# Finer staging ring for the phase-one x gathers, with reworked pacing on the Pool queue, a later load of the wide indices and later zero pads

A Trainium2 kernel in raw Bass, reviewed for correctness before it was run.

## The reference

~~~python
import numpy as np
import jax
import jax.numpy as jnp
def _softmax(x, axis=-1):
    return jax.nn.softmax(x, axis=axis)
def _gelu(x):
    return jax.nn.gelu(x, approximate=True)
def _silu(x):
    return jax.nn.silu(x)
def _sigmoid(x):
    return jax.nn.sigmoid(x)
def _layernorm(x, axis=-1, eps=1e-05):
    m = jnp.mean(x, axis=axis, keepdims=True)
    v = jnp.var(x, axis=axis, keepdims=True)
    return (x - m) / jnp.sqrt(v + eps)
def _scatter_add(tgt, idx, src, axis=0):
    return tgt.at[idx].add(src)
def _segment_sum(src, seg, n):
    return jax.ops.segment_sum(src, seg, n)
kernel_name = 'mk_gnn_ffn_d1_gnn_r8_ab3d14'
def setup_inputs(seed: int=0):
    np.random.seed(seed)
    _w = jnp.asarray
    def _rec_inputs():
        import jax
        import jax.numpy as jnp
        _gk = jax.random.key(seed)
        x = -0.0003713 + 1 * jax.random.normal(jax.random.fold_in(_gk, 1), (12500, 256), jnp.float32)
        _s = jax.random.randint(jax.random.fold_in(_gk, 2), (100000,), 0, 12500, jnp.int32)
        _d = jax.random.randint(jax.random.fold_in(_gk, 3), (100000,), 0, 12500, jnp.int32)
        _loop = jnp.arange(12500, dtype=jnp.int32)
        src = jnp.concatenate([_s, _d, _loop])
        dst = jnp.concatenate([_d, _s, _loop])
        _o = jnp.argsort(dst, stable=True)
        src = src[_o]
        dst = dst[_o]
        return (x, src, dst)
    x, src, dst = _rec_inputs()
    def _L0_gnn_setup():
        import jax, jax.numpy as jnp
        import numpy as np
        N, F_IN, H, C = (6250, 256, 4, 64)
        E = 100000
        NEG_SLOPE = 0.2
        LN_EPS = 1e-05
        key = jax.random.key(seed)
        ks = jax.random.split(key, 8)
        x = jax.random.normal(ks[0], (N, F_IN), dtype=jnp.float32)
        edge_index = jax.random.randint(ks[1], (2, E), 0, N, dtype=jnp.int32)
        W = jax.random.normal(ks[2], (F_IN, H * C), dtype=jnp.float32) * (1.0 / np.sqrt(F_IN))
        att_src = jax.random.normal(ks[3], (H, C), dtype=jnp.float32) * (1.0 / np.sqrt(C))
        att_dst = jax.random.normal(ks[4], (H, C), dtype=jnp.float32) * (1.0 / np.sqrt(C))
        bias = jnp.zeros((H * C,), dtype=jnp.float32)
        ln_gamma = jnp.ones((H * C,), dtype=jnp.float32)
        ln_beta = jnp.zeros((H * C,), dtype=jnp.float32)
        return {'x': x, 'edge_index': edge_index, 'W': W, 'att_src': att_src, 'att_dst': att_dst, 'bias': bias, 'ln_gamma': ln_gamma, 'ln_beta': ln_beta}
    _L0_gnn_all = _L0_gnn_setup()
    _L0_gnn_in = {k: v for k, v in _L0_gnn_all.items() if k in ('W', 'att_src', 'att_dst', 'bias', 'ln_gamma', 'ln_beta')}
    del _L0_gnn_all
    def _L0_ffn_setup():
        import math
        import jax, jax.numpy as jnp
        import numpy as np
        CAPACITY_FACTOR = 1.25
        TOP_K = 2
        LN_EPS = 1e-05
        def _layer_norm(x, gamma, beta):
            mu = jnp.mean(x, axis=-1, keepdims=True)
            var = jnp.var(x, axis=-1, keepdims=True)
            return (x - mu) * jax.lax.rsqrt(var + LN_EPS) * gamma + beta
        key = jax.random.key(seed)
        ks = jax.random.split(key, 4)
        B, S, D, F, E = (8, 512, 256, 512, 8)
        x = jax.random.normal(ks[0], (B, S, D), dtype=jnp.float32)
        Wr = jax.random.normal(ks[1], (D, E), dtype=jnp.float32) / np.sqrt(D)
        br = jnp.zeros((E,), jnp.float32)
        W1 = jax.random.normal(ks[2], (E, D, F), dtype=jnp.float32) / np.sqrt(D)
        b1 = jnp.zeros((E, F), jnp.float32)
        W2 = jax.random.normal(ks[3], (E, F, D), dtype=jnp.float32) / np.sqrt(F)
        b2 = jnp.zeros((E, D), jnp.float32)
        gamma = jnp.ones((D,), jnp.float32)
        beta = jnp.zeros((D,), jnp.float32)
        return {'x': x, 'Wr': Wr, 'br': br, 'W1': W1, 'b1': b1, 'W2': W2, 'b2': b2, 'gamma': gamma, 'beta': beta}
    _L0_ffn_all = _L0_ffn_setup()
    _L0_ffn_in = {k: v for k, v in _L0_ffn_all.items() if k in ('Wr', 'br', 'W1', 'b1', 'W2', 'b2', 'gamma', 'beta')}
    del _L0_ffn_all
    return {'x': x, 'src': src, 'dst': dst, 'L0_gnn_W': _L0_gnn_in['W'], 'L0_gnn_att_src': _L0_gnn_in['att_src'], 'L0_gnn_att_dst': _L0_gnn_in['att_dst'], 'L0_gnn_bias': _L0_gnn_in['bias'], 'L0_gnn_ln_gamma': _L0_gnn_in['ln_gamma'], 'L0_gnn_ln_beta': _L0_gnn_in['ln_beta'], 'L0_ffn_Wr': _L0_ffn_in['Wr'], 'L0_ffn_br': _L0_ffn_in['br'], 'L0_ffn_W1': _L0_ffn_in['W1'], 'L0_ffn_b1': _L0_ffn_in['b1'], 'L0_ffn_W2': _L0_ffn_in['W2'], 'L0_ffn_b2': _L0_ffn_in['b2'], 'L0_ffn_gamma': _L0_ffn_in['gamma'], 'L0_ffn_beta': _L0_ffn_in['beta']}
def reference(x, src, dst, L0_gnn_W, L0_gnn_att_src, L0_gnn_att_dst, L0_gnn_bias, L0_gnn_ln_gamma, L0_gnn_ln_beta, L0_ffn_Wr, L0_ffn_br, L0_ffn_W1, L0_ffn_b1, L0_ffn_W2, L0_ffn_b2, L0_ffn_gamma, L0_ffn_beta):
    import jax
    import jax.numpy as jnp
    def _L0_gnn_ref(x, edge_index, W, att_src, att_dst, bias, ln_gamma, ln_beta):
        import jax, jax.numpy as jnp
        import numpy as np
        N, F_IN, H, C = (6250, 256, 4, 64)
        E = 100000
        NEG_SLOPE = 0.2
        LN_EPS = 1e-05
        n = x.shape[0]
        loops = jnp.arange(n, dtype=edge_index.dtype)
        src = jnp.concatenate([edge_index[0], loops])
        dst = jnp.concatenate([edge_index[1], loops])
        h = (x @ W).reshape(n, H, C)
        a_src = jnp.einsum('nhc,hc->nh', h, att_src)
        a_dst = jnp.einsum('nhc,hc->nh', h, att_dst)
        alpha = a_src[src] + a_dst[dst]
        alpha = jax.nn.leaky_relu(alpha, NEG_SLOPE)
        amax = jax.ops.segment_max(alpha, dst, num_segments=n)
        alpha = jnp.exp(alpha - amax[dst])
        asum = jax.ops.segment_sum(alpha, dst, num_segments=n)
        alpha = alpha / (asum[dst] + 1e-16)
        msg = alpha[:, :, None] * h[src]
        out = jax.ops.segment_sum(msg, dst, num_segments=n)
        out = out.reshape(n, H * C) + bias
        mu = out.mean(axis=-1, keepdims=True)
        var = out.var(axis=-1, keepdims=True)
        out = (out - mu) * jax.lax.rsqrt(var + LN_EPS) * ln_gamma + ln_beta
        return jax.nn.relu(out)
    def _L0_ffn_ref(x, Wr, br, W1, b1, W2, b2, gamma, beta):
        import math
        import jax, jax.numpy as jnp
        import numpy as np
        CAPACITY_FACTOR = 1.25
        TOP_K = 2
        LN_EPS = 1e-05
        def _layer_norm(x, gamma, beta):
            mu = jnp.mean(x, axis=-1, keepdims=True)
            var = jnp.var(x, axis=-1, keepdims=True)
            return (x - mu) * jax.lax.rsqrt(var + LN_EPS) * gamma + beta
        B, S, D = x.shape
        E = Wr.shape[1]
        N = B * S
        K = TOP_K
        logits = jnp.mean(x, axis=1) @ Wr + br
        routing_weights = jax.nn.softmax(logits, axis=-1)
        capacity = float(math.ceil(N * CAPACITY_FACTOR / E))
        expected_loads = routing_weights.sum(axis=0) * (N / B)
        scale = jnp.where(expected_loads > capacity, capacity / expected_loads, 1.0)
        routing_weights = jax.nn.softmax(routing_weights * scale, axis=-1)
        rw_tok = jnp.broadcast_to(routing_weights[:, None, :], (B, S, E)).reshape(N, E)
        top_w, top_i = jax.lax.top_k(rw_tok, K)
        top_w = jax.nn.softmax(top_w, axis=-1)
        xf = x.reshape(N, D)
        h = jax.nn.gelu(jnp.einsum('nd,edf->enf', xf, W1) + b1[:, None, :], approximate=False)
        y = jnp.einsum('enf,efd->end', h, W2) + b2[:, None, :]
        w_dense = jnp.zeros((N, E), x.dtype).at[jnp.arange(N)[:, None], top_i].add(top_w)
        out = jnp.einsum('ne,end->nd', w_dense, y).reshape(B, S, D)
        out = _layer_norm(out + x, gamma, beta)
        return out
    edge_index = jnp.stack([src, dst])
    x = x + _L0_gnn_ref(_layernorm(x, axis=-1), edge_index, L0_gnn_W, L0_gnn_att_src, L0_gnn_att_dst, L0_gnn_bias, L0_gnn_ln_gamma, L0_gnn_ln_beta)
    x = x + _L0_ffn_ref(_layernorm(x, axis=-1)[None], L0_ffn_Wr, L0_ffn_br, L0_ffn_W1, L0_ffn_b1, L0_ffn_W2, L0_ffn_b2, L0_ffn_gamma, L0_ffn_beta)[0]
    return x
_drawn_inputs = setup_inputs
def setup_inputs(seed=0):
    import zlib
    import numpy as np
    out = dict(_drawn_inputs(seed))
    spreads = {'L0_gnn_bias': (0.0, 0.1),
     'L0_gnn_ln_gamma': (1.0, 0.2),
     'L0_gnn_ln_beta': (0.0, 0.1),
     'L0_ffn_br': (0.0, 0.8),
     'L0_ffn_b1': (0.0, 0.406),
     'L0_ffn_b2': (0.0, 0.277),
     'L0_ffn_gamma': (1.0, 0.2),
     'L0_ffn_beta': (0.0, 0.1)}
    factors = {}
    for name, (base, spread) in spreads.items():
        noise = np.random.default_rng([zlib.crc32(name.encode()), seed]).standard_normal(out[name].shape)
        drawn = base * np.exp(spread * noise) if base else spread * noise
        out[name] = jnp.asarray(drawn.astype(out[name].dtype))
    for name, factor in factors.items():
        out[name] = (out[name] * factor).astype(out[name].dtype)
    return out
~~~

## The kernel before

This version passed the check below.

Parts that the change does not touch are left out, as marked.

~~~python
from contextlib import ExitStack
import math
import concourse.bass as bass
from concourse import mybir
F32 = mybir.dt.float32
BF16 = mybir.dt.bfloat16
I16 = mybir.dt.int16
I32 = mybir.dt.int32
U32 = mybir.dt.uint32
ALU = mybir.AluOpType
ACT = mybir.ActivationFunctionType
X = mybir.AxisListType.X
P = 128
TILES = 14
EARLY = 10
ACT_TILES = 4
CHUNK = TILES * P
GATHERS = TILES - 1
WALK = 5
RING = 4
ROWS_RING = 4
PAIR_RING = 4
TOP16 = (1 << 15) - 1
NEG_SLOPE, LN_EPS, DEN_EPS = 0.2, 1e-5, 1e-16
ROOT_SEED = 1597463007.0
BIG = 1e30
CAPACITY_FACTOR = 1.25
GROUP = 512
def sure_rounds(chunks):
    return ((chunks | RING - 1) - 3) // RING
def sizes(N, E):
    chunks = -(-E // CHUNK)
# ... lines 33 to 36 left out
    groups = -(-N // GROUP)
    return chunks, steps, blocks, groups
class At:
    def __init__(self, k, mul, off):
        self.k, self.mul, self.off = k, mul, off
    def number(self, lead=0):
        return self.k * self.mul + (self.off + lead)
    def slot(self, lead=0, ring=None):
        return (self.off + lead) % (ring or self.mul)
    def landed(self, dmas, lead=0, ring=None):
        ring = ring or self.mul
        return self.k * (16 * dmas * (self.mul // ring)) + 16 * dmas * ((self.off + lead) // ring + 1)
class Ticks:
    def __init__(self, sem, names, back):
        self.sem, self.names, self.back, self.at = sem, names.split(), back, 0
        assert len(set(self.names)) == len(self.names)
    def mark(self, name, ins):
        assert self.names[self.at % len(self.names)] == name, (name, self.names[self.at % len(self.names)])
        self.at += 1
        ins.then_inc(self.sem, 1)
    def value(self, name, at, lead=0):
        n = len(self.names)
        return at.k * (n * at.mul) + ((at.off + lead + self.back) * n + self.names.index(name) + 1)
    def wait(self, eng, name, at, lead=0):
        eng.wait_ge(self.sem, self.value(name, at, lead))
# ... lines 62 to 67 left out
    def credit(self, eng, ahead=(), rounds=0):
        full = self.back - (rounds or bool(ahead))
        self.at = self.names.index(ahead[0]) if ahead else 0
        eng.sem_inc(self.sem, len(self.names) * full + self.at)
    def rest(self, eng, ahead, then=None):
        n, a = self.names.index(then[0]) if then else len(self.names), self.at
        assert self.names[a - len(ahead):a] == list(ahead)
        if a < n:
            eng.wait_ge(self.sem, len(self.names) * (self.back - 1) + a)
            eng.sem_inc(self.sem, n - a)
        self.at = n if then else 0
def build(nc, x, src_t, dst, W, att_src, att_dst, g_bias, g_gamma, g_beta, Wr, br, W1, b1, W2, b2,
          f_gamma, f_beta, out, N, E):
    D = x.shape[1]
    H, C = att_src.shape
    NE, _, F = W1.shape
    KD, KF = D // P, F // P
    chunks, STEPS, BLOCKS, GROUPS = sizes(N, E)
    SURE = sure_rounds(chunks)
    HC1 = H * (C + 1)
    ONE, AS, AD = HC1, HC1 + 1, HC1 + 1 + H
    TW = AD + H
    R5 = 1 + H
    SR = R5 * TILES
    SHIFT, HAS = HC1, HC1 + H
    AW = HAS + 1
    SCHED = 256
    assert N + 2 * P <= TOP16
    assert STEPS + 8 <= SCHED and SR <= P and D == H * C
    QB = GROUP // P
    PAIRS = BLOCKS // 2
    PAIR = 2 * P
    LOADED = PAIRS // PAIR_RING * PAIR_RING + 3
    SCHED_AT = (3 * PAIR_RING, 9 * PAIR_RING, 11 * PAIR_RING)
    assert PAIRS >= 12 * PAIR_RING and LOADED * 2 <= BLOCKS + ROWS_RING - 1
    QL = -(-(N - (GROUPS - 1) * GROUP) // P)
    XO_ROWS = (GROUPS + 1) * GROUP
    X_ROUNDS = (PAIRS - 5) // RING
    X_CHUNKS = X_ROUNDS * RING + 7
    assert 0 < X_ROUNDS < SURE and X_CHUNKS <= chunks and X_CHUNKS <= PAIRS + 2
    with ExitStack() as ctx:
        def sb(name, shape, dt=F32):
            return ctx.enter_context(nc.sbuf_tensor(name, shape, dt))
        def sem(name):
            return ctx.enter_context(nc.semaphore(name))
        bank = [ctx.enter_context(nc.psum_tensor(f"bank{i}", [P, 512], F32)) for i in range(8)]
        table = nc.dram_tensor("table", [BLOCKS * P, TW], F32, kind="Internal").ap()
        dst16 = nc.dram_tensor("dst16", [chunks * CHUNK], I16, kind="Internal").ap()
        x_src = nc.dram_tensor("x_src", [X_CHUNKS * P, D], F32, kind="Internal").ap()
        x_mid = nc.dram_tensor("x_mid", [XO_ROWS, D], F32, kind="Internal").ap()
# ... lines 118 to 121 left out
        eps = sb("eps", [P, 1])
        zeros = sb("zeros", [P, D])
        g_aff = sb("g_aff", [P, 3, D])
        f_aff = sb("f_aff", [P, 2, D])
# ... lines 126 to 131 left out
        gap = sb("gap", [1, 256], I32)
        lows = sb("lows", [1, 3, 256])
        s_both = sb("s_both", [P, 2, 256])
        s_cmp = sb("s_cmp", [P, 256])
        s_col = sb("s_col", [P, 2, 4])
        s_out = sb("s_out", [P, 2, 2])
        s_diag = sb("s_diag", [P, 2, 2, P])
        step_tab = sb("step_tab", [1, 2, SCHED], I32)
        w_tab = sb("w_tab", [P, SCHED])
        tot_i = sb("tot_i", [1, 2], I32)
        spare = sb("spare", [1, TILES], I32)
        turn = sb("turn", [1, 3])
        idx = [sb(f"idx{i}", [P, TILES], I32) for i in range(RING)]
        dst_s = sb("dst_s", [SR, 2, P], I16)
        dst_b = sb("dst_b", [P, 2, CHUNK], I16)
        tab_w = sb("tab_w", [P, RING, TW])
        x_w = sb("x_w", [P, RING, D])
        xe = sb("xe", [P, 2, D])
        xeT = sb("xeT", [P, KD, P])
        xst = sb("xst", [P, 6])
        xmv = sb("xmv", [P, 2])
        xln = sb("xln", [P, 2])
        rows = sb("rows", [P, RING, TILES, TW])
        msg = sb("msg", [P, 2, TILES, HC1])
        oh = sb("oh", [P, 2, TILES, P])
# ... lines 157 to 215 left out
        flat_msg = msg[:, :, :, :].rearrange("p a t c -> p (a t c)")
        flat_rows = rows[:, :, :, :].rearrange("p a t c -> p (a t c)")
        flat_oh = oh[:, :, :, :].rearrange("p a t n -> p (a t n)")
        def part(flat, at, *shape):
            names = "abcd"[:len(shape)]
            assert at + math.prod(shape) <= flat.shape[1]
            return flat[:, at:at + math.prod(shape)].rearrange(
                f"p ({' '.join(names)}) -> p {' '.join(names)}", **dict(zip(names, shape)))
        n_in, n_row, n_xT = PAIR_RING * 2 * D, PAIR_RING * 2 * TW, 4 * KD * P
        x_in = part(flat_msg, 0, PAIR_RING, 2, D)
        row_out = part(flat_msg, n_in, PAIR_RING, 2, TW)
        xT = part(flat_msg, n_in + n_row, 2, 2, KD, P)
        w_att = part(flat_msg, n_in + n_row + n_xT, KD, 2, D)
        hT = part(flat_msg, 0, 2 * KF, GROUP)
        fxn = part(flat_msg, 2 * TILES * HC1 - 2 * QB * D, 2, QB, D)
        assert 2 * TILES * HC1 - 2 * QB * D >= max(TILES * HC1, 2 * KF * GROUP)
        slot_size, n_w = TILES * TW, 2 * KD * F
        EP = chunks * TILES
        wide = flat_rows[:, 0:EP].bitcast(I32)
        x_idx = flat_oh[:, 0:X_CHUNKS * TILES].bitcast(I32)
        assert 2 * EP <= GATHERS * TW
        x_parts = [slice(i, min(i + GATHERS, X_CHUNKS)) for i in range(0, X_CHUNKS, GATHERS)]
        narrow = flat_rows[:, EP:2 * EP].bitcast(I16)[:, 0:EP]
        fx = part(flat_rows, 0, 3, QB, D)
        w1_sb = part(flat_rows, slot_size, 2, KD, F)
        w2_sb = part(flat_rows, slot_size + n_w, 2, KF, D)
        fo = part(flat_rows, slot_size + 2 * n_w, 2, QB, D)
        fxT = part(flat_rows, 3 * slot_size, 2, KD, GROUP)
        assert 3 * QB * D <= slot_size and slot_size + 2 * n_w + 2 * QB * D <= 3 * slot_size
        s_w = sem("s_w")
        s_att = sem("s_att")
        s_aff = sem("s_aff")
        s_x = [sem(f"s_x{i}") for i in range(PAIR_RING)]
        s_tab = [sem(f"s_tab{i}") for i in range(PAIR_RING)]
        s_pad = sem("s_pad")
        s_sched = sem("s_sched")
        s_wide = sem("s_wide")
        s_narrow = sem("s_narrow")
        s_dst16 = sem("s_dst16")
# ... lines 255 to 259 left out
        s_xidx = sem("s_xidx")
        s_xrow = [sem(f"s_xrow{i}") for i in range(RING - 1)]
        s_xsrc = [sem(f"s_xsrc{i}") for i in range(RING - 1)]
        s_xe = [sem(f"s_xe{i}") for i in range(2)]
        s_mid = sem("s_mid")
# ... lines 265 to 275 left out
        s_nested = sem("s_nested")
        s_granted = sem("s_granted")
        s_dve_held = sem("s_dve_held")
        s_sp_held = sem("s_sp_held")
# ... lines 280 to 283 left out
        MSGS = [f"msg{i}" for i in range((TILES - ACT_TILES) // 2)]
# ... lines 285 to 289 left out
        FIRST_ROW = 6
# ... lines 291 to 296 left out
        ROOT = "v vh seed sq0 t0 r0 sq1 t1 r1 sq2 t2 rstd".split()
        DVE3_A = ["st", "mv"] + ROOT + ["xn", "xT"]
        ROOT2 = [n + "'" for n in ROOT]
        HID = [f"h{i}" for i in range(2 * KF)]
# ... lines 301 to 319 left out
        N_ATT = 3
        N_WX = N_ATT + 1
        N_LOWS = N_WX + 9
        N_DIAG = N_LOWS + 1 + 2 * 9 + 4
        N_SETUP = N_DIAG + 2
        N_MEAN = N_SETUP + 1 + 2
        N_EXP = [N_MEAN + 4, N_MEAN + 13, N_MEAN + 20]
        N_TOP = N_EXP[2] + 3
        N_EXPERT = N_TOP + 5
        WTOP = 9
# ... lines 330 to 337 left out
        def hold(eng, counted):
            eng.sem_inc(counted, 1)
        def walk(eng, total, step, long=False, late=0):
            for j in range(-4, 2):
                step(At(0, RING, j), -j, 5)
# ... lines 343 to 353 left out
            with eng.If(total > SURE * RING + 3):
                with eng.Fori(SURE, (STEPS - 3) // RING, WALK) as far:
                    with eng.If(far * RING + 3 < total):
# ... lines 357 to 359 left out
                        hold(eng, s_nested)
        def among(lo, hi):
            return [lo <= lag <= hi for lag in (-2, -1, 0, 1, 2, 3, 4, 5)]
        def behind(total):
            return At(total // RING, RING, 2), At(total // RING, RING, 3)
        def each_pair(begin, end):
            return [At(p // PAIR_RING, PAIR_RING, p % PAIR_RING) for p in range(begin, end)]
        def stored_x(eng):
            for i in range(RING - 1):
                eng.wait_ge(s_xsrc[i], 16 * len(x_parts[i::RING - 1]))
                hold(eng, s_nested)
        def rows_landed(at, lead, hi):
            if hi > 2:
                return at.landed(GATHERS, lead)
            return at.landed(TILES, lead) - 16 * len(range(at.slot(lead), X_ROUNDS * RING + 5, RING))
        def steps_to_run(eng):
            eng.wait_ge(s_setup, N_SETUP)
            return eng.value_load(tot_i[0:1, 0:1], min_val=3, max_val=STEPS)
        @block.sync
        def _(sp):
            sp.dma_start(wx[:, :, 0:D], W.rearrange("(k p) n -> p k n", p=P)).then_inc(s_w, 16)
            def load_pair(at, lead):
                sp.dma_start(x_in[:, at.slot(lead), :, :],
                             x[bass.ds(at.number(lead) * PAIR, PAIR), :].rearrange("(p b) d -> p b d", b=2))\
                  .then_inc(s_x[at.slot(lead)], 16)
            for b in range(3):
                load_pair(At(0, PAIR_RING, 0), b)
            sp.wait_ge(s_setup, 1)
            sp.dma_start(first[:, 0:chunks],
                         dst[0:chunks * CHUNK].rearrange("(a c e) -> a c e", a=1, e=CHUNK)[:, :, 0],
                         allow_slow_non_contiguous=True).then_inc(s_sched, 16)
            for i, v in enumerate((g_bias, g_gamma, g_beta)):
                sp.dma_start(g_aff[:, i, :], row(v).to_broadcast([P, D])).then_inc(s_aff, 16)
            sp.dma_start(wr_sb[:, :, :], Wr.rearrange("(k p) e -> p k e", p=P)).then_inc(s_fwr, 16)
            sp.dma_start(rt[:, 0, :], row(br)).then_inc(s_fwr, 16)
            for i, v in enumerate((f_gamma, f_beta)):
                sp.dma_start(f_aff[:, i, :], row(v).to_broadcast([P, D])).then_inc(s_fwr, 16)
            sp.dma_start(wide, dst[0:P * EP].rearrange("(p e) -> p e", p=P)).then_inc(s_wide, 16)
            def pair(at, more):
                if more:
                    p1_pe.wait(sp, "T*", at, -2)
                    hold(sp, s_sp_held)
                    p1_dve.wait(sp, "stats*", at, -2)
                    hold(sp, s_sp_held)
                    load_pair(at, 3)
                p1_act.wait(sp, "lg1", at)
                hold(sp, s_sp_held)
                sp.dma_start(table[bass.ds(at.number() * PAIR, PAIR), :].rearrange("(p b) c -> p b c", b=2),
                             row_out[:, at.slot(), :, :]).then_inc(s_tab[at.slot()], 16)
            def pairs(begin, end):
                with sp.Fori(begin // PAIR_RING, end // PAIR_RING) as k:
                    for j in range(PAIR_RING):
                        pair(At(k, PAIR_RING, j), True)
            def load_edges(at):
                slot = at.slot(1)
                c = sp.value_load(step_tab[0:1, 1, bass.ds(at.number(5), 1)], min_val=0, max_val=chunks - 1)
                sp.dma_start(idx[slot][:, :], src_t[bass.ds(c * P, P), :]).then_inc(s_idx[slot], 16)
            def load_dst(slot, c):
                sp.dma_start(dst_s[:, slot, :], dst16.rearrange("(t o e) -> t o e", o=1, e=P)
                             [bass.ds(c * TILES, TILES), :, :].to_broadcast([TILES, R5, P])).then_inc(s_dst[slot], 16)
                sp.dma_start(dst_b[:, slot, :], dst16.rearrange("(a e) -> a e", e=CHUNK)
                             [bass.ds(c, 1), :].to_broadcast([P, CHUNK])).then_inc(s_dst[slot], 16)
            def load_window(at, lead):
                slot = at.slot(lead)
                w = sp.value_load(step_tab[0:1, 0, bass.ds(at.number(lead), 1)], min_val=0, max_val=N)
                sp.dma_start(tab_w[:, slot, :], table[bass.ds(w, P), :]).then_inc(s_win[slot], 16)
                sp.dma_start(x_w[:, slot, :], x[bass.ds(w, P), :]).then_inc(s_win[slot], 16)
            def load_x(slot, c):
                sp.dma_start(xe[:, slot, :], x_src[bass.ds(c * P, P), :]).then_inc(s_xe[slot], 16)
            def step(at, lo, hi):
                before, prev, own, ahead, far, to_row, to_turn, to_load = among(lo, hi)
                if to_load:
                    dve2.wait(sp, "xstat", at, -1)
                    hold(sp, s_sp_held)
                    pe2.wait(sp, "xT", at, -1)
                    hold(sp, s_sp_held)
                    load_x(at.slot(5, 2), sp.value_load(step_tab[0:1, 1, bass.ds(at.number(5), 1)],
                                                        min_val=0, max_val=X_CHUNKS - 1))
                if ahead:
                    sp.wait_ge(s_rows[at.slot(1)], rows_landed(at, 1, hi))
                    hold(sp, s_sp_held)
                    load_edges(at)
                if far:
                    dve2.wait(sp, "ohT^", at)
                    hold(sp, s_sp_held)
                    load_dst(at.slot(0, 2), sp.value_load(step_tab[0:1, 1, bass.ds(at.number(4), 1)],
                                                          min_val=0, max_val=chunks - 1))
                if prev and at.off > 1:
                    sp.wait_ge(s_mid, at.k * (16 * RING) + 16 * (at.off - 1))
                    hold(sp, s_sp_held)
                sp2.skip(sp, ["stored"], at)
                if prev:
                    dve2.wait(sp, "xmid", at)
                    hold(sp, s_sp_held)
                    w = sp.value_load(step_tab[0:1, 0, bass.ds(at.number(-1), 1)], min_val=0, max_val=N)
                    sp.dma_start(x_mid[bass.ds(w, P), :], x_o[:, at.slot(-1, 2), 0:D]).then_inc(s_mid, 16)
                    if ahead:
                        load_window(at, 3)
            sp2.credit(sp, rounds=4)
            pairs(0, SCHED_AT[1])
            sp.wait_ge(s_narrow, 1)
            hold(sp, s_sp_held)
            sp.dma_start(dst16[0:P * EP].rearrange("(p e) -> p e", p=P), narrow).then_inc(s_dst16, 16)
            pairs(SCHED_AT[1], PAIRS // PAIR_RING * PAIR_RING)
            for at in each_pair(PAIRS // PAIR_RING * PAIR_RING, PAIRS):
                pair(at, False)
            total = steps_to_run(sp)
            sp.wait_ge(s_dst16, 16)
            hold(sp, s_sp_held)
            for j in range(2):
                load_dst(j, sp.value_load(step_tab[0:1, 1, j:j + 1], min_val=0, max_val=chunks - 1))
            for j in range(PAIR_RING):
                sp.wait_ge(s_tab[j], 16 * (len(range(j, PAIRS, PAIR_RING)) + 1))
                sp.wait_ge(s_x[j], 16 * len(range(j, LOADED, PAIR_RING)))
            sp.wait_ge(s_pad, 16 * (len(pads) - PAIR_RING))
            for j in range(RING):
                load_window(At(0, RING, 0), j)
            stored_x(sp)
            load_x(0, sp.value_load(step_tab[0:1, 1, 0:1], min_val=0, max_val=X_CHUNKS - 1))
            walk(sp, total, step)
            last, over_last = behind(total)
            def load_group(at, lead):
                sp.dma_start(fx[:, at.slot(lead), :, :],
                             x_mid[bass.ds(at.number(lead) * GROUP, GROUP), :].rearrange("(q p) d -> p q d", p=P))\
                  .then_inc(s_fx[at.slot(lead)], 16)
            dve2.wait(sp, MSGS[-1], last, -2)
            hold(sp, s_sp_held)
            act2.wait(sp, "msgs", last, -2)
            hold(sp, s_sp_held)
            load_group(At(0, 3, 0), 0)
# ... lines 490 to 497 left out
            for slot in range(2):
                sp.wait_ge(s_dst[slot], (total + (2 + 2 - slot)) // 2 * 32)
                hold(sp, s_sp_held)
                sp.wait_ge(s_xe[slot], 16 * len(range(slot, X_CHUNKS, 2)))
                hold(sp, s_sp_held)
            sp.wait_ge(s_setup, N_TOP)
            picked = [sp.value_load(top_ii[0:1, i:i + 1], min_val=0, max_val=NE - 1) for i in range(2)]
            for i, e in enumerate(picked):
                sp.dma_start(w1_sb[:, i, :, :],
                             W1[bass.ds(e, 1), :, :].rearrange("o (k p) f -> p (o k) f", p=P)).then_inc(s_fw1[i], 16)
                sp.dma_start(b1_sb[:, i, :], b1[bass.ds(e, 1), :].rearrange("o (k p) -> p (o k)", p=P),
                             allow_slow_non_contiguous=True).then_inc(s_fb1, 16)
            for i, e in enumerate(picked):
                sp.dma_start(w2_sb[:, i, :, :],
                             W2[bass.ds(e, 1), :, :].rearrange("o (k p) f -> p (o k) f", p=P)).then_inc(s_fw2, 16)
                sp.dma_start(b2_sb[:, i, :], b2[bass.ds(e, 1), :].to_broadcast([P, D])).then_inc(s_fw2, 16)
            sp.wait_ge(s_mid, total * 16)
            hold(sp, s_sp_held)
            sp3.credit(sp)
            with sp.Fori(0, (GROUPS - 1) // 6) as k:
                for j in range(6):
# ... lines 519 to 523 left out
                    hold(sp, s_sp_held)
                    sp.dma_start(out[bass.ds(at2.number() * GROUP, GROUP), :].rearrange("(q p) d -> p q d", p=P),
                                 fo[:, at2.slot(), :, :]).then_inc(s_stored, 16)
                    sp.wait_ge(s_stored, at2.k * 32 + 16 * (j + 1))
# ... lines 528 to 531 left out
            hold(sp, s_sp_held)
            tail = [(r, min(P, N - r)) for r in range((GROUPS - 1) * GROUP, N, P)]
            for q, (r, n) in enumerate(tail):
                sp.dma_start(out[r:r + n, :], fo[0:n, last.slot(), q, :]).then_inc(s_stored, 16)
            sp.wait_ge(s_stored, 16 * (GROUPS - 1 + len(tail)))
            for j in range(3):
                sp.wait_ge(s_fx[j], 16 * len([g for g in range(GROUPS + 1) if g % 3 == j]))
        @block.gpsimd
        def _(pool):
# ... lines 541 to 543 left out
            pool.memset(eps[:, :], LN_EPS).then_inc(s_const, 1)
            pool.memset(zeros[:, :], 0.0).then_inc(s_const, 1)
            pool.memset(ident[:, :], 0.0).then_inc(s_const, 1)
            pool.wait_ge(s_const, 5)
            pool.affine_select(out=ident[:, :], in_=ident[:, :], compare_op=ALU.not_equal, fill=1.0, base=0,
                               pattern=[[-1, P]], channel_multiplier=1).then_inc(s_const, 1)
            pool.memset(row_out[:, :, :, :], 1.0).then_inc(s_pool, 1)
            pool.memset(newseg[:, :, :], 1.0).then_inc(s_pool, 1)
            pool.memset(acc[:, :], 1.0).then_inc(s_pool, 1)
            pool.memset(carry[:, :], 0.0).then_inc(s_pool, 1)
            pool.memset(mask[:, :], 0.0).then_inc(s_pool, 1)
            pool.memset(x_o[:, :, :], 0.0).then_inc(s_pool, 1)
            pool.memset(turn[:, :], 0.0)
            pool.memset(rows[:, :, GATHERS, :], 1.0).then_inc(s_pool, 1)
            def gather_x(c):
                i, r = divmod(c, GATHERS)
                slot = i % (RING - 1)
                if r == 0 and i >= RING - 1:
                    pool.wait_ge(s_xsrc[slot], 16 * (i // (RING - 1)))
                    hold(pool, s_granted)
                if c > 1:
                    p1_pe.wait(pool, "T*", each_pair(c - 2, c - 1)[0])
                    hold(pool, s_granted)
                pool.indirect_dma_start(flat_rows[:, bass.ds((slot + 1) * slot_size + r * D, D)], None, x,
                                        bass.IndirectOffsetOnAxis(ap=x_idx[:, c * TILES + GATHERS:(c + 1) * TILES], axis=0),
                                        bounds_check=None, oob_is_err=False).then_inc(s_xrow[slot], 16)
                if r == 1 and i > 0:
                    store_x(i - 1)
            def store_x(i):
                slot, part = i % (RING - 1), x_parts[i]
                pool.wait_ge(s_xrow[slot], 16 * sum(p.stop - p.start for p in x_parts[slot:i + 1:RING - 1]))
                hold(pool, s_granted)
                pool.dma_start(x_src.rearrange("(q i) d -> q (i d)", i=X_CHUNKS)[:, part.start * D:part.stop * D],
                               flat_rows[:, bass.ds((slot + 1) * slot_size, (part.stop - part.start) * D)])\
                    .then_inc(s_xsrc[slot], 16)
            pool.wait_ge(s_xidx, 16)
            for c in range(X_CHUNKS // 6):
                gather_x(c)
            pool.wait_ge(s_wide, 16)
            pool.tensor_scalar(narrow, wide, float(TOP16), None, ALU.min).then_inc(s_narrow, 1)
            for c in range(X_CHUNKS // 6, X_CHUNKS - 6):
                gather_x(c)
            total = steps_to_run(pool)
            for j in range(RING):
                c = pool.value_load(step_tab[0:1, 1, j:j + 1], min_val=0, max_val=chunks - 1)
                pool.dma_start(idx[j][:, :], src_t[bass.ds(c * P, P), :]).then_inc(s_first_idx, 16)
            for c in range(X_CHUNKS - 6, X_CHUNKS):
                gather_x(c)
            store_x(len(x_parts) - 1)
            pool.wait_ge(s_first_idx, 16 * RING)
            for j in range(RING):
                pool.sem_inc(s_idx[j], 16)
            for j in range(PAIR_RING):
                pool.wait_ge(s_tab[j], 16 * (len(range(j, PAIRS, PAIR_RING)) + 1))
            pool.wait_ge(s_dst16, 16)
            def gather(at, lo, hi):
                slot = at.slot(1)
                if not among(lo, hi)[3]:
                    return
                if at.off + 1 == 1:
                    stored_x(pool)
                pool.wait_ge(s_idx[slot], at.landed(1, 1))
                hold(pool, s_granted)
                act2.wait(pool, "msgs", at, -3)
                hold(pool, s_granted)
                dve2.wait(pool, MSGS[-1], at, -3)
                hold(pool, s_granted)
                if at.off > -1:
                    pool.wait_ge(s_turn, at.k * (2 * RING) + 2 * (at.off + 1))
                    hold(pool, s_granted)
                pe2.wait(pool, "expand*", at, -3)
                pool.tensor_tensor(turn[:, 0:1], turn[:, 2:3], turn[:, 2:3], ALU.add).then_inc(s_turn, 1)
                n_tiles = GATHERS if hi > 2 else TILES
                for t in range(n_tiles):
                    if t == FIRST_ROW:
                        pe2.wait(pool, "lT^", at, -2)
                        pool.tensor_tensor(turn[:, 1:2], turn[:, 2:3], turn[:, 2:3], ALU.add).then_inc(s_turn, 1)
                    pool.indirect_dma_start(rows[:, slot, t, :], None, table,
                                            bass.IndirectOffsetOnAxis(ap=idx[slot][:, t:t + 1], axis=0),
                                            bounds_check=None, oob_is_err=False).then_inc(s_rows[slot], 16)
            walk(pool, total, gather, late=2)
            last = behind(total)[0]
            act2.wait(pool, "msgs", last, -3)
            hold(pool, s_granted)
            dve2.wait(pool, MSGS[-1], last, -3)
            hold(pool, s_granted)
            for t in range(TILES):
                pool.dma_start(spare[0:1, t:t + 1], src_t[0:1, t:t + 1]).then_inc(s_rows[RING - 1], 16)
        @block.tensor
        def _(pe):
# ... lines 634 to 653 left out
            def pair(at, more):
# ... lines 655 to 659 left out
                for b in range(2):
# ... lines 661 to 664 left out
                    p1_pe.mark(("R0", "R1")[b], mm)
            def pairs(begin, end):
                with pe.Fori(begin // PAIR_RING, end // PAIR_RING) as k:
                    for j in range(PAIR_RING):
# ... lines 669 to 688 left out
            total = steps_to_run(pe)
            def step(at, lo, hi):
                s, q = at.slot(0, 2), at.slot(-1, 2)
                before, prev, own, ahead, far, to_row, to_turn, to_load = among(lo, hi)
                def sums(tiles, of, lead, name):
                    for t in tiles:
                        if t == TILES - ACT_TILES:
                            act2.wait(pe, "msgs0", at, lead)
                        elif t == TILES - ACT_TILES // 2:
                            act2.wait(pe, "msgs", at, lead)
                        elif t % 2 == 0 and t // 2 < len(MSGS):
                            dve2.wait(pe, MSGS[t // 2], at, lead)
                        mm = pe.matmul(psA, oh[:, of, t, :], msg[:, of, t, :], start=(t == 0), stop=(t == TILES - 1))
                    pe2.mark(name, mm)
# ... lines 703 to 722 left out
                if to_row:
                    dve2.wait(pe, MSGS[-1], at)
                    act2.wait(pe, "xT", at, -1)
                    for k in range(KD):
# ... lines 727 to 730 left out
                if to_turn:
                    pe.wait_ge(s_xe[at.slot(4, 2)], at.landed(1, 4, 2))
                    dve2.wait(pe, MSGS[-1], at)
                    act2.wait(pe, "carry", at)
                    act2.wait(pe, "xT", at, -1)
# ... lines 736 to 814 left out
            def last_group(at):
                n = QL * P
                dve3.wait(pe, "xT", at, -1)
                for f in range(2 * KF):
# ... lines 819 to 821 left out
                    for k in range(KD):
                        mm = pe.matmul(psU[f % len(psU)][:, 0:n], w1_sb[:, e, k, fk * P:(fk + 1) * P],
                                       fxT[:, at.slot(), k, 0:n], start=(k == 0), stop=(k == KD - 1))
                    pe3.mark(HID[f], mm)
                pe3.skip(pe, ["half", "xT"], at)
                dve3.wait(pe, "res", at, -1)
                for q in range(QL):
                    for f in range(2 * KF):
                        e, fk = divmod(f, KF)
                        if q == 0:
                            act3.wait(pe, HID[f], at)
# ... lines 833 to 835 left out
            fin_act.wait(pe, "lhs", fin)
            pe.matmul(psZ, m_lhs[:, 0:1], x_o[:, 0, 0:D + 1], start=False, stop=False, skip_group_check=True)
            pe.drain().then_inc(s_once, 1)
            pe.wait_ge(s_setup, N_MEAN)
# ... lines 840 to 852 left out
            with pe.Fori(0, (GROUPS - 1) // 2) as k:
                for j in range(2):
                    group(At(k, 2, j))
            last_group(At(0, 2, GROUPS - 1))
        @block.scalar
        def _(act):
            for i, v in enumerate((att_src, att_dst)):
                act.dma_start(att[:, i, :], v.rearrange("(a h) c -> a (h c)", a=1).to_broadcast([P, D])).then_inc(s_att, 16)
            act.dma_start(x_idx, src_t[0:X_CHUNKS * P, :].rearrange("(q i) t -> q (i t)", i=X_CHUNKS)).then_inc(s_xidx, 16)
            act.preload_act_table_set("natural_log_exp_and_others")
            p1_act.credit(act, ahead=["ln*", "rstd*"])
            act.wait_ge(s_const, 6)
            for i, (r, n) in enumerate(pads):
                act.dma_start(x_mid[r:r + n, :], zeros[0:n, :]).then_inc(s_tab[i] if i < PAIR_RING else s_pad, 16)
            act.wait_ge(s_pool, 7)
            def pair_rstd(at, lead):
                s = at.slot(lead)
                p1_dve.wait(act, "mv*", at, lead - 1)
                p1_act.mark("ln*", act.activation(y1[:, s, :, 0], mv1[:, s, :, 1], ACT.Ln, bias=eps[:, 0:1]))
                p1_act.wait(act, "ln*", at, lead - 1)
                p1_act.mark("rstd*", act.activation(y1[:, s, :, 1], y1[:, s, :, 0], ACT.Exp, scale=-0.5))
            def pair(at, more):
                s = at.slot()
                p1_act.wait(act, "rstd*", at, -1)
                act.wait_ge(s_tab[s], at.k * 16 + 16)
                for b in range(2):
                    ps, y = psH[at.off % 2 * 2 + b], y1[:, s, b, 1:2]
# ... lines 880 to 882 left out
                                               ACT.Copy, scale=y))
                    p1_act.mark(("lg0", "lg1")[b],
                                act.activation(row_out[:, s, b, AS:TW], ps[:, D:D + 2 * H], ACT.Copy, scale=y))
                if more:
                    pair_rstd(at, 1)
            pair_rstd(At(0, PAIR_RING, 0), 0)
            p1_act.rest(act, ["ln*", "rstd*"])
            with act.Fori(0, PAIRS // PAIR_RING) as k:
                for j in range(PAIR_RING):
                    pair(At(k, PAIR_RING, j), True)
            for at in each_pair(PAIRS // PAIR_RING * PAIR_RING, PAIRS):
                pair(at, at.number() < PAIRS - 1)
            act2.credit(act, rounds=4)
            stored_x(act)
            total = steps_to_run(act)
            def step(at, lo, hi):
                s, q = at.slot(0, 2), at.slot(-1, 2)
                before, prev, own, ahead, far, to_row, to_turn, to_load = among(lo, hi)
                def copy_one_hots(to):
                    half = TILES // 2
                    for i in range(2):
                        ins = act.activation(to[:, i * half:(i + 1) * half, :],
                                             psO[i].rearrange("p (t n) -> p t n", n=P), ACT.Copy)
                    return ins
                def messages(tiles, name):
                    for t in tiles:
# ... lines 909 to 936 left out
                if far:
                    act.wait_ge(s_rows[at.slot(2)], rows_landed(at, 2, hi))
                    act2.wait(act, "xrow", at, -1)
                    pe2.wait(act, "lT^", at, -1)
                    act2.mark("asrc^", act.activation(asrc[:, :].rearrange("p (t r) -> p t r", r=R5),
                                                      rows[:, at.slot(2), :, ONE:AD], ACT.Copy))
# ... lines 943 to 1046 left out
        def _(dve):
# ... lines 1048 to 1152 left out
            dve2.credit(dve, rounds=4)
            def step(at, lo, hi, beside=None):
                s, q = at.slot(0, 2), at.slot(-1, 2)
                s4, q4, n4 = at.slot(), at.slot(-1), at.slot(1)
# ... lines 1157 to 1203 left out
                if own:
                    pe2.wait(dve, "expand*", at, -1)
                mark(own, "EDGE_V", lambda: dve.tensor_reduce(
                    edge_v[:, :, :], psE.rearrange("p (t a r) -> p t r a", a=3, r=2 * H), X, ALU.add))
# ... lines 1208 to 1273 left out
                if ahead or far:
                    pe2.wait(dve, "lT^", at)
                mark(ahead, "NODE_V*", lambda: dve.tensor_reduce(
                    node_v[:, :, :], psM.rearrange("p (t a r) -> p t r a", a=3, r=R5), X, ALU.add))
# ... lines 1278 to 1288 left out
                if far:
                    pe2.wait(dve, "expand*", at, -1)
                    pe2.wait(dve, "turned^", at, -2)
                    done("node^")
# ... lines 1293 to 1508 left out
def kernel(**inputs):
# ... lines 1510 to 1512 left out
    N, E = inputs["x"].shape[0], inputs["src"].shape[0]
# ... lines 1514 to 1527 left out
    args = [nc.dram_tensor(f"in_{k}", a.shape, mybir.dt.from_np(a.dtype), kind="ExternalInput").ap()
            for k, a in arrays.items()]
    args.append(nc.dram_tensor("out_0", (N, rows.shape[1]), F32, kind="ExternalOutput").ap())
# ... lines 1531 to 1533 left out
PAD_NODE = 1 << 20
_WEIGHTS = ["L0_gnn_W", "L0_gnn_att_src", "L0_gnn_att_dst", "L0_gnn_bias", "L0_gnn_ln_gamma", "L0_gnn_ln_beta",
# ... lines 1536 to 1538 left out
~~~

## The change

The change lets the pre-gather of `x` rows stream in batches of three through a ring of twelve batches. Writing `x_src` back then overlaps the gathers instead of trailing whole slots. Each gather is paced behind the tensor engine by a tiny Pool add into `x_turn` that carries the wait, in place of a sequencer hold. The `wide` load moves behind the first eight pairs and the `x_mid` zero pads move behind phase one, so neither competes with early traffic. The first row of table gathers drops waits on work that has not yet happened.

~~~diff
--- before.py
+++ after.py
@@ -15,8 +15,10 @@
 EARLY = 10
 ACT_TILES = 4
 CHUNK = TILES * P
 GATHERS = TILES - 1
+X_BATCH = 3
+X_SLOT = GATHERS // X_BATCH * X_BATCH
 WALK = 5
 RING = 4
 ROWS_RING = 4
 PAIR_RING = 4
@@ -140,8 +142,9 @@
         w_tab = sb("w_tab", [P, SCHED])
         tot_i = sb("tot_i", [1, 2], I32)
         spare = sb("spare", [1, TILES], I32)
         turn = sb("turn", [1, 3])
+        x_turn = sb("x_turn", [1, X_CHUNKS])
         idx = [sb(f"idx{i}", [P, TILES], I32) for i in range(RING)]
         dst_s = sb("dst_s", [SR, 2, P], I16)
         dst_b = sb("dst_b", [P, 2, CHUNK], I16)
         tab_w = sb("tab_w", [P, RING, TW])
@@ -233,9 +236,10 @@
         EP = chunks * TILES
         wide = flat_rows[:, 0:EP].bitcast(I32)
         x_idx = flat_oh[:, 0:X_CHUNKS * TILES].bitcast(I32)
         assert 2 * EP <= GATHERS * TW
-        x_parts = [slice(i, min(i + GATHERS, X_CHUNKS)) for i in range(0, X_CHUNKS, GATHERS)]
+        x_parts = [slice(i, min(i + X_BATCH, X_CHUNKS)) for i in range(0, X_CHUNKS, X_BATCH)]
+        x_ring = X_SLOT * (RING - 1) // X_BATCH
         narrow = flat_rows[:, EP:2 * EP].bitcast(I16)[:, 0:EP]
         fx = part(flat_rows, 0, 3, QB, D)
         w1_sb = part(flat_rows, slot_size, 2, KD, F)
         w2_sb = part(flat_rows, slot_size + n_w, 2, KF, D)
@@ -393,9 +397,8 @@
             sp.dma_start(wr_sb[:, :, :], Wr.rearrange("(k p) e -> p k e", p=P)).then_inc(s_fwr, 16)
             sp.dma_start(rt[:, 0, :], row(br)).then_inc(s_fwr, 16)
             for i, v in enumerate((f_gamma, f_beta)):
                 sp.dma_start(f_aff[:, i, :], row(v).to_broadcast([P, D])).then_inc(s_fwr, 16)
-            sp.dma_start(wide, dst[0:P * EP].rearrange("(p e) -> p e", p=P)).then_inc(s_wide, 16)
             def pair(at, more):
                 if more:
                     p1_pe.wait(sp, "T*", at, -2)
                     hold(sp, s_sp_held)
@@ -455,9 +458,11 @@
                     sp.dma_start(x_mid[bass.ds(w, P), :], x_o[:, at.slot(-1, 2), 0:D]).then_inc(s_mid, 16)
                     if ahead:
                         load_window(at, 3)
             sp2.credit(sp, rounds=4)
-            pairs(0, SCHED_AT[1])
+            pairs(0, 2 * PAIR_RING)
+            sp.dma_start(wide, dst[0:P * EP].rearrange("(p e) -> p e", p=P)).then_inc(s_wide, 16)
+            pairs(2 * PAIR_RING, SCHED_AT[1])
             sp.wait_ge(s_narrow, 1)
             hold(sp, s_sp_held)
             sp.dma_start(dst16[0:P * EP].rearrange("(p e) -> p e", p=P), narrow).then_inc(s_dst16, 16)
             pairs(SCHED_AT[1], PAIRS // PAIR_RING * PAIR_RING)
@@ -470,9 +475,9 @@
                 load_dst(j, sp.value_load(step_tab[0:1, 1, j:j + 1], min_val=0, max_val=chunks - 1))
             for j in range(PAIR_RING):
                 sp.wait_ge(s_tab[j], 16 * (len(range(j, PAIRS, PAIR_RING)) + 1))
                 sp.wait_ge(s_x[j], 16 * len(range(j, LOADED, PAIR_RING)))
-            sp.wait_ge(s_pad, 16 * (len(pads) - PAIR_RING))
+            sp.wait_ge(s_pad, 16 * len(pads))
             for j in range(RING):
                 load_window(At(0, RING, 0), j)
             stored_x(sp)
             load_x(0, sp.value_load(step_tab[0:1, 1, 0:1], min_val=0, max_val=X_CHUNKS - 1))
@@ -554,35 +559,38 @@
             pool.memset(mask[:, :], 0.0).then_inc(s_pool, 1)
             pool.memset(x_o[:, :, :], 0.0).then_inc(s_pool, 1)
             pool.memset(turn[:, :], 0.0)
             pool.memset(rows[:, :, GATHERS, :], 1.0).then_inc(s_pool, 1)
+            def stage(c):
+                c %= x_ring * X_BATCH
+                return (c // X_SLOT + 1) * slot_size + c % X_SLOT * D
             def gather_x(c):
-                i, r = divmod(c, GATHERS)
-                slot = i % (RING - 1)
-                if r == 0 and i >= RING - 1:
-                    pool.wait_ge(s_xsrc[slot], 16 * (i // (RING - 1)))
-                    hold(pool, s_granted)
+                i, r = divmod(c, X_BATCH)
+                if r == 0 and i >= x_ring:
+                    for j in range(RING - 1):
+                        pool.wait_ge(s_xsrc[j], 16 * len(range(j, i - 1, RING - 1)))
+                        hold(pool, s_granted)
                 if c > 1:
                     p1_pe.wait(pool, "T*", each_pair(c - 2, c - 1)[0])
-                    hold(pool, s_granted)
-                pool.indirect_dma_start(flat_rows[:, bass.ds((slot + 1) * slot_size + r * D, D)], None, x,
+                    pool.tensor_tensor(x_turn[:, c:c + 1], turn[:, 2:3], turn[:, 2:3], ALU.add)
+                pool.indirect_dma_start(flat_rows[:, bass.ds(stage(c), D)], None, x,
                                         bass.IndirectOffsetOnAxis(ap=x_idx[:, c * TILES + GATHERS:(c + 1) * TILES], axis=0),
-                                        bounds_check=None, oob_is_err=False).then_inc(s_xrow[slot], 16)
+                                        bounds_check=None, oob_is_err=False).then_inc(s_xrow[i % (RING - 1)], 16)
                 if r == 1 and i > 0:
                     store_x(i - 1)
             def store_x(i):
-                slot, part = i % (RING - 1), x_parts[i]
-                pool.wait_ge(s_xrow[slot], 16 * sum(p.stop - p.start for p in x_parts[slot:i + 1:RING - 1]))
+                j, part = i % (RING - 1), x_parts[i]
+                pool.wait_ge(s_xrow[j], 16 * sum(p.stop - p.start for p in x_parts[j:i + 1:RING - 1]))
                 hold(pool, s_granted)
                 pool.dma_start(x_src.rearrange("(q i) d -> q (i d)", i=X_CHUNKS)[:, part.start * D:part.stop * D],
-                               flat_rows[:, bass.ds((slot + 1) * slot_size, (part.stop - part.start) * D)])\
-                    .then_inc(s_xsrc[slot], 16)
+                               flat_rows[:, bass.ds(stage(part.start), (part.stop - part.start) * D)])\
+                    .then_inc(s_xsrc[j], 16)
             pool.wait_ge(s_xidx, 16)
-            for c in range(X_CHUNKS // 6):
+            for c in range(X_CHUNKS // 3):
                 gather_x(c)
             pool.wait_ge(s_wide, 16)
             pool.tensor_scalar(narrow, wide, float(TOP16), None, ALU.min).then_inc(s_narrow, 1)
-            for c in range(X_CHUNKS // 6, X_CHUNKS - 6):
+            for c in range(X_CHUNKS // 3, X_CHUNKS - 6):
                 gather_x(c)
             total = steps_to_run(pool)
             for j in range(RING):
                 c = pool.value_load(step_tab[0:1, 1, j:j + 1], min_val=0, max_val=chunks - 1)
@@ -603,21 +611,25 @@
                 if at.off + 1 == 1:
                     stored_x(pool)
                 pool.wait_ge(s_idx[slot], at.landed(1, 1))
                 hold(pool, s_granted)
-                act2.wait(pool, "msgs", at, -3)
-                hold(pool, s_granted)
-                dve2.wait(pool, MSGS[-1], at, -3)
-                hold(pool, s_granted)
+                first_row = lo == 1
+                if not first_row:
+                    act2.wait(pool, "msgs", at, -3)
+                    hold(pool, s_granted)
+                    dve2.wait(pool, MSGS[-1], at, -3)
+                    hold(pool, s_granted)
                 if at.off > -1:
                     pool.wait_ge(s_turn, at.k * (2 * RING) + 2 * (at.off + 1))
                     hold(pool, s_granted)
-                pe2.wait(pool, "expand*", at, -3)
+                if not first_row:
+                    pe2.wait(pool, "expand*", at, -3)
                 pool.tensor_tensor(turn[:, 0:1], turn[:, 2:3], turn[:, 2:3], ALU.add).then_inc(s_turn, 1)
                 n_tiles = GATHERS if hi > 2 else TILES
                 for t in range(n_tiles):
                     if t == FIRST_ROW:
-                        pe2.wait(pool, "lT^", at, -2)
+                        if not first_row:
+                            pe2.wait(pool, "lT^", at, -2)
                         pool.tensor_tensor(turn[:, 1:2], turn[:, 2:3], turn[:, 2:3], ALU.add).then_inc(s_turn, 1)
                     pool.indirect_dma_start(rows[:, slot, t, :], None, table,
                                             bass.IndirectOffsetOnAxis(ap=idx[slot][:, t:t + 1], axis=0),
                                             bounds_check=None, oob_is_err=False).then_inc(s_rows[slot], 16)
@@ -861,10 +873,10 @@
             act.dma_start(x_idx, src_t[0:X_CHUNKS * P, :].rearrange("(q i) t -> q (i t)", i=X_CHUNKS)).then_inc(s_xidx, 16)
             act.preload_act_table_set("natural_log_exp_and_others")
             p1_act.credit(act, ahead=["ln*", "rstd*"])
             act.wait_ge(s_const, 6)
-            for i, (r, n) in enumerate(pads):
-                act.dma_start(x_mid[r:r + n, :], zeros[0:n, :]).then_inc(s_tab[i] if i < PAIR_RING else s_pad, 16)
+            for j in range(PAIR_RING):
+                act.sem_inc(s_tab[j], 16)
             act.wait_ge(s_pool, 7)
             def pair_rstd(at, lead):
                 s = at.slot(lead)
                 p1_dve.wait(act, "mv*", at, lead - 1)
@@ -891,8 +903,10 @@
                 for j in range(PAIR_RING):
                     pair(At(k, PAIR_RING, j), True)
             for at in each_pair(PAIRS // PAIR_RING * PAIR_RING, PAIRS):
                 pair(at, at.number() < PAIRS - 1)
+            for r, n in pads:
+                act.dma_start(x_mid[r:r + n, :], zeros[0:n, :]).then_inc(s_pad, 16)
             act2.credit(act, rounds=4)
             stored_x(act)
             total = steps_to_run(act)
             def step(at, lo, hi):
~~~

## The check

The check is the build for the chip, then a run in the instruction-level simulator with its race detector on. The run must end, and the outputs must be finite and agree with the reference within bounds. The ways it can end:

A. it passes
B. a data race: two accesses to the same memory (SBUF, PSUM or DRAM) that nothing orders, a PSUM bank conflict among them
C. a semaphore race: a wait that different increments can meet, or an increment or clear that is not ordered with a wait and can change what the wait sees
D. deadlock or hang: instructions wait on each other for ever, whether the build finds the cycle, the simulator stops, or the run times out
E. NaN or inf turns up in an output or on the way
F. wrong values: finite, but they differ from the reference by more than the check allows
G. a read of memory that was never written or still holds another tile's data, or an access out of bounds
H. the build refuses the kernel: no space, an operand or instruction that the hardware rules do not allow, or a check of the builder such as low-precision accumulation
I. the chip stops the program with an error

## The review, before the run

Sizes: E=212500 gives 119 chunks. PAIRS is 50, so `X_CHUNKS` is 51. `X_SLOT` is 12, `x_ring` is 12, and there are 17 full parts.

**Staging ring, safe.** `stage(c)` wraps at 36, and 12 divides by 3, so a part never straddles a slot. The highest column used is 12*256=3072, below tile 13 at 13*269=3497, so the `rows[:, :, GATHERS, :]` memset is not touched. Reuse starts at i=12. The wait covers `range(j, i - 1, RING - 1)`, that is 4, 4 and 3 stores. Those are exactly stores 0..10, all that have been issued by then, and they include part 0.

**`s_xrow`, safe.** `store_x(i)` runs at the second gather of part i+1. Part i+3, the next user of that semaphore, is not yet issued, so the full count can only mean parts up to i. The last part has three chunks, and `store_x(16)` is called explicitly.

**`stored_x`, safe.** It follows `x_parts[i::RING - 1]`: 6, 6 and 5 stores.

**`wide`/`narrow`, safe.** SP loads `wide` after pair 7. Pool needs it after c=16, which is paced by `T*` of step 14. SP needs `s_narrow` only at pair 36. There is no cycle.

**`s_tab`, safe.** The act `sem_inc` of 16 replaces the pad DMAs' credit and precedes act's own wait. SP's stores come after `lg1`. `s_idx` is already credited this way.

**Pads, safe.** SP waits for `16 * len(pads)` before any window work, hence before every `x_mid` store. `zeros` is covered by `s_const` 6, provided no left-out line rewrites it.

**First row, safe.** `lo == 1` holds only at j=-1 in the visible prologue and fills rows slot 0. Tiles 0 to 12 of that slot, the ones it gathers into, held only `wide` and `narrow`, which `s_dst16` releases. `table` is complete through `s_tab`. The x staging uses slots 1 to 3.

**Space.** `x_turn` adds 204 bytes per partition. The visible large tensors are well below the limit.

**Least trusted: the new read of `turn`.** `pool.tensor_tensor(x_turn[:, c:c + 1], turn[:, 2:3], turn[:, 2:3], ALU.add)` first runs at c=2. `turn` is written by `pool.memset(turn[:, :], 0.0)`, which has no increment of its own. The next `s_pool` increment comes from the rows memset, and the visible waiter on it is `act.wait_ge(s_pool, 7)`.

Previously `turn` was first read in phase two, after Pool's `s_tab` waits. Those descend from act's work behind `s_pool` 7, so the memset was ordered by a long path.

Now Pool reaches the read after only `s_xidx` and `T*` of step 0. Act issues the `x_idx` DMA before it waits on Pool at all. Step 0's `T*` is the transpose of pair 1. It needs `x_in` and the identity, which is `s_const` 6, and Pool's affine_select posts that before the `turn` memset. Act's wait on `s_pool` need not have happened. So nothing visible orders the memset before the read except Pool's own program order.

This kernel does not treat program order as enough on Pool. It has `pool.wait_ge(s_const, 5)` between the memset and the in-place select of `ident`, and a wait on `s_turn` before rewriting `turn[:, 0:1]`. `x_turn` gives each write its own column, which avoids write-after-write but not this read-after-write.

The Trainium skill's GPSIMD page limits the silicon hazard to partitions written by a different Q7 core. One partition would therefore probably be right on the chip, but a detector that counts only semaphores would report it. Two things could save the change: a left-out tensor or vector wait on `s_pool`, or a detector that accepts same-engine order on Pool.

Values would be unaffected: the adds are dummies and every gather index mapping is unchanged.

Chances: A 36%, B 52%, C 4%, D 3%, E 1%, F 1%, G 1%, H 2%, I 0%.

Forecast: B

## The result

The version failed with a data race.

~~~text
RaceCondition: Single-core race (core 0)
READ(turn) without proper synchronization with prior op WRITE(turn) which is Pool instruction #18, but this READ is only synchronized with Pool instructions through #11.
Prior Instruction I-2844 :  PL Memset out=[dt.float32@turn_set:[[3, 1], [1, 3]]] mode=Const constant=0 
Current Instruction I-2854 :  PL TensorTensor wait:S[p1_pe]>=13 out=[dt.float32@x_turn_set+2:[[51, 1], [1, 1]]] in=[dt.float32@turn_set+2:[[3, 1], [1, 1]], dt.float32@turn_set+2:[[3, 1], [1, 1]]] op=AluOpType.add 
~~~

## The repair

A later version passed the same check. Against the failing version:

~~~diff
--- before.py
+++ after.py
@@ -565,19 +565,19 @@
                 return (c // X_SLOT + 1) * slot_size + c % X_SLOT * D
             def gather_x(c):
                 i, r = divmod(c, X_BATCH)
                 if r == 0 and i >= x_ring:
                     for j in range(RING - 1):
                         pool.wait_ge(s_xsrc[j], 16 * len(range(j, i - 1, RING - 1)))
                         hold(pool, s_granted)
                 if c > 1:
                     p1_pe.wait(pool, "T*", each_pair(c - 2, c - 1)[0])
-                    pool.tensor_tensor(x_turn[:, c:c + 1], turn[:, 2:3], turn[:, 2:3], ALU.add)
+                    pool.tensor_tensor(x_turn[:, c:c + 1], zeros[0:1, 0:1], zeros[0:1, 0:1], ALU.add)
                 pool.indirect_dma_start(flat_rows[:, bass.ds(stage(c), D)], None, x,
                                         bass.IndirectOffsetOnAxis(ap=x_idx[:, c * TILES + GATHERS:(c + 1) * TILES], axis=0),
                                         bounds_check=None, oob_is_err=False).then_inc(s_xrow[i % (RING - 1)], 16)
                 if r == 1 and i > 0:
                     store_x(i - 1)
             def store_x(i):
                 j, part = i % (RING - 1), x_parts[i]
                 pool.wait_ge(s_xrow[j], 16 * sum(p.stop - p.start for p in x_parts[j:i + 1:RING - 1]))
                 hold(pool, s_granted)
~~~

## Why

**The fault.** The change replaced a sequencer hold in `gather_x` with a Pool instruction that reads `turn`:

`pool.tensor_tensor(x_turn[:, c:c + 1], turn[:, 2:3], turn[:, 2:3], ALU.add)`

`turn` is written once before this, by `pool.memset(turn[:, :], 0.0)`, which carries no increment. The report names exactly this pair. The reading instruction writes `x_turn_set+2`, so c is 2. The `if c > 1` guard makes that the first gather to contain the add.

**What the wait covers.** The add carries the wait printed as `S[p1_pe]>=13`, the wait on `T*`. The report says this orders it behind Pool instructions only through #11, while the memset is #18.

The printed code agrees with those numbers. Counting back from the `turn` memset at #18, `x_o` is #17, `mask` #16, `carry` #15, `acc` #14, `newseg` #13, `row_out` #12, and the `affine_select` on `ident` is #11. The tensor engine therefore knows of Pool's work up to the identity and no further. That fits a transpose that needs only the identity and `x_in`.

The other wait shown that Pool has passed since that `affine_select` is `s_xidx`. It comes from a DMA that act issues before act waits on anything from Pool. Pool's own program order is left, and the detector does not accept it.

**Why the version before passed.** `gather_x` did not read `turn`. Its first visible read was in `gather`, after Pool's waits on `s_tab`. Those stores follow act's `lg1`, and act's work follows `act.wait_ge(s_pool, 7)`. The seven `s_pool` increments shown end with the `rows` memset, which comes after the `turn` memset. That long path ordered the read.

**The repair.** One line changes: both inputs become `zeros[0:1, 0:1]`. The memset of `zeros` ends in `.then_inc(s_const, 1)`, and Pool itself runs `pool.wait_ge(s_const, 5)` before the `affine_select`. Act's later wait for 6 fits a total of 6 with the `affine_select`'s own increment; in that case 5 is the full count before it and includes `zeros` (three lines at the head of Pool's block are left out). The write also precedes #11 in Pool order.

This cures the race: the operand is now one whose write is ordered by a semaphore. The add still carries the `p1_pe` wait and still writes its own column of `x_turn`, so the pacing is unchanged.

The staging ring, the `s_xsrc` counts, the moved `wide` load, the moved pads and the `first_row` branches are left unchanged by the repair. They had no part in this failure.

**Not settled.** Whether the adds for later c would also be reported is not shown, because the tensor engine may by then be ordered behind act in lines left out. An increment on the `turn` memset with a Pool wait before `gather_x` should also serve (not run).

## On a chip

Probably no harm. The Trainium skill's GPSIMD engine reference describes stale reads on silicon where a Pool instruction reads partitions that a different Q7 core wrote, and `turn` is a one-partition tensor served by one core. In the code shown the sum in `x_turn` is never read, so a stale value would change nothing; no chip run is shown.

## The review in hindsight

The review named the instruction, the missing order and the letter. The deciding step was to trace what Pool has waited for at c=2, ending in "nothing visible orders the memset before the read except Pool's own program order". The report's "through #11" confirms the path it traced: counted back from #18, #11 is the `affine_select` that posts the identity.

It also read the detector's rule from the kernel's own habits, the `pool.wait_ge(s_const, 5)` before the select and the wait on `s_turn`. It kept 36% on a pass for two stated reasons. One was an unseen wait on `s_pool` in left-out lines, which could not be closed by reading. The other was a detector that accepts same-engine order on Pool, which those habits already spoke against. It set the silicon question apart correctly by noting the single partition.

## What to carry to other kernels

When a change adds a small instruction only to carry a wait, check its dummy operands like any others: find who wrote them and which semaphore orders that write before the new, earlier read. A write without an increment may have been ordered until now only by a long path through other engines, and an earlier reader may lose that path. On Pool the check does not take program order as an ordering. Here, reading a constant whose memset the same engine had already waited for removed the race with no added wait.
